# PSUM placement and ring depth of the transposed probability blocks in the attention stage

A Trainium2 kernel in raw Bass, reviewed for correctness before it was run.

## The reference

~~~python
import numpy as np
import jax
import jax.numpy as jnp
def _softmax(x, axis=-1):
    return jax.nn.softmax(x, axis=axis)
def _gelu(x):
    return jax.nn.gelu(x, approximate=True)
def _silu(x):
    return jax.nn.silu(x)
def _sigmoid(x):
    return jax.nn.sigmoid(x)
def _layernorm(x, axis=-1, eps=1e-05):
    m = jnp.mean(x, axis=axis, keepdims=True)
    v = jnp.var(x, axis=axis, keepdims=True)
    return (x - m) / jnp.sqrt(v + eps)
def _scatter_add(tgt, idx, src, axis=0):
    return tgt.at[idx].add(src)
def _segment_sum(src, seg, n):
    return jax.ops.segment_sum(src, seg, n)
kernel_name = 'mk_gnn_resnorm_d4_gnn_r8_581206'
def setup_inputs(seed: int=0):
    np.random.seed(seed)
    _w = jnp.asarray
    def _rec_inputs():
        import jax
        import jax.numpy as jnp
        _gk = jax.random.key(seed)
        x = -0.0002117 + 1 * jax.random.normal(jax.random.fold_in(_gk, 1), (1250, 512), jnp.float32)
        src = jax.random.randint(jax.random.fold_in(_gk, 2), (40000,), 0, 1250, jnp.int32)
        dst = jnp.minimum((1250 * jax.random.uniform(jax.random.fold_in(_gk, 3), (40000,)) ** 2.0).astype(jnp.int32), 9999)
        _o = jnp.argsort(dst, stable=True)
        src = src[_o]
        dst = dst[_o]
        edge_attr_128 = -5.16925e-05 + 1.00005 * jax.random.normal(jax.random.fold_in(_gk, 11), (40000, 128), jnp.float32)
        edge_weight = jax.random.uniform(jax.random.fold_in(_gk, 13), (40000,), jnp.float32, 0.0, 0.999996)
        return (x, src, dst, edge_attr_128, edge_weight)
    x, src, dst, edge_attr_128, edge_weight = _rec_inputs()
    def _L0_gnn_setup():
        import jax, jax.numpy as jnp
        import numpy as np
        N = 6250
        IN_CH = 512
        OUT_CH = 512
        DEG = 32
        E = N * DEG
        key = jax.random.key(seed)
        kx, kwc, kwn, kb, ke = jax.random.split(key, 5)
        x = jax.random.normal(kx, (N, IN_CH), dtype=jnp.float32)
        bound = 1.0 / np.sqrt(IN_CH)
        wc = jax.random.uniform(kwc, (IN_CH, OUT_CH), minval=-bound, maxval=bound, dtype=jnp.float32)
        wn = jax.random.uniform(kwn, (IN_CH, OUT_CH), minval=-bound, maxval=bound, dtype=jnp.float32)
        bias = jax.random.uniform(kb, (OUT_CH,), minval=-bound, maxval=bound, dtype=jnp.float32)
        src = jnp.repeat(jnp.arange(N, dtype=jnp.int64), DEG)
        dst = jax.random.randint(ke, (E,), 0, N, dtype=jnp.int64)
        edge_index = jnp.stack([src, dst], axis=0)
        return {'x': x, 'wc': wc, 'wn': wn, 'bias': bias, 'edge_index': edge_index}
    _L0_gnn_all = _L0_gnn_setup()
    _L0_gnn_in = {k: v for k, v in _L0_gnn_all.items() if k in ('wc', 'wn', 'bias')}
    del _L0_gnn_all
    def _L1_gnn_setup():
        import jax, jax.numpy as jnp
        import numpy as np
        D = 512
        H = 8
        DH = D // H
        F = 256
        L = 2
        N = 2500
        E = 40000
        EPS = 1e-05
        def _xavier(key, shape):
            fan_out, fan_in = (shape[-2], shape[-1])
            lim = float(np.sqrt(6.0 / (fan_in + fan_out)))
            return jax.random.uniform(key, shape, jnp.float32, -lim, lim)
        def _batchnorm(x, g, b):
            mu = jnp.mean(x, axis=0)
            var = jnp.mean(jnp.square(x - mu), axis=0)
            return (x - mu) * jax.lax.rsqrt(var + EPS) * g + b
        def _layernorm(x, g, b):
            mu = jnp.mean(x, axis=-1, keepdims=True)
            var = jnp.mean(jnp.square(x - mu), axis=-1, keepdims=True)
            return (x - mu) * jax.lax.rsqrt(var + EPS) * g + b
        key = jax.random.key(seed)
        ks = jax.random.split(key, 12)
        src = jax.random.normal(ks[0], (N, D), jnp.float32)
        edge_index = jax.random.randint(ks[1], (2, E), 0, N)
        return {'src': src, 'edge_index': edge_index, 'Wq': _xavier(ks[2], (L, D, D)), 'bq': jnp.zeros((L, D), jnp.float32), 'Wk': _xavier(ks[3], (L, D, D)), 'Wv': _xavier(ks[4], (L, D, D)), 'Wo': _xavier(ks[5], (L, D, D)), 'bo': jnp.zeros((L, D), jnp.float32), 'W1': _xavier(ks[6], (L, F, D)), 'b1': jnp.zeros((L, F), jnp.float32), 'W2': _xavier(ks[7], (L, D, F)), 'b2': jnp.zeros((L, D), jnp.float32), 'g1': jnp.ones((L, D), jnp.float32), 'beta1': jnp.zeros((L, D), jnp.float32), 'g2': jnp.ones((L, D), jnp.float32), 'beta2': jnp.zeros((L, D), jnp.float32), 'ln_g': jnp.ones((D,), jnp.float32), 'ln_b': jnp.zeros((D,), jnp.float32)}
    _L1_gnn_all = _L1_gnn_setup()
    _L1_gnn_in = {k: v for k, v in _L1_gnn_all.items() if k in ('Wq', 'bq', 'Wk', 'Wv', 'Wo', 'bo', 'W1', 'b1', 'W2', 'b2', 'g1', 'beta1', 'g2', 'beta2', 'ln_g', 'ln_b')}
    del _L1_gnn_all
    def _L2_gnn_setup():
        import jax, jax.numpy as jnp
        import numpy as np
        N = 1250
        E = 20000
        D_IN = 512
        D_OUT = 512
        key = jax.random.key(seed)
        k1, k2, k3, k4, k5 = jax.random.split(key, 5)
        x = jax.random.normal(k1, (N, D_IN), dtype=jnp.float32)
        edge_index = jax.random.randint(k2, (2, E), 0, N, dtype=jnp.int64)
        edge_attr = jax.random.uniform(k3, (E,), dtype=jnp.float32)
        W = jax.random.normal(k4, (D_IN, D_OUT), dtype=jnp.float32) * 0.05
        b = jax.random.normal(k5, (D_OUT,), dtype=jnp.float32) * 0.05
        return {'x': x, 'edge_index': edge_index, 'edge_attr': edge_attr, 'W': W, 'b': b}
    _L2_gnn_all = _L2_gnn_setup()
    _L2_gnn_in = {k: v for k, v in _L2_gnn_all.items() if k in ('W', 'b')}
    del _L2_gnn_all
    def _L3_gnn_setup():
        import jax, jax.numpy as jnp
        import numpy as np
        LN_EPS = 1e-05
        def layer_norm(x, g, b):
            m = jnp.mean(x, axis=-1, keepdims=True)
            v = jnp.mean(jnp.square(x - m), axis=-1, keepdims=True)
            return (x - m) * jax.lax.rsqrt(v + LN_EPS) * g + b
        key = jax.random.key(seed)
        ks = jax.random.split(key, 16)
        N, E, D, ED = (6250, 100000, 512, 128)
        s = lambda k, shape, fan: (jax.random.normal(k, shape, jnp.float32) * (1.0 / np.sqrt(fan))).astype(jnp.float32)
        return {'node_feats': jax.random.normal(ks[0], (N, D), jnp.float32), 'edge_index': jax.random.randint(ks[1], (2, E), 0, N, jnp.int64), 'edge_attr': jax.random.normal(ks[2], (E, ED), jnp.float32), 'W_edge': s(ks[3], (ED, D), ED), 'b_edge': jnp.zeros((D,), jnp.float32), 'eps': jnp.zeros((), jnp.float32), 'W1': s(ks[4], (D, 2 * D), D), 'b1': jnp.zeros((2 * D,), jnp.float32), 'g1': jnp.ones((2 * D,), jnp.float32), 'be1': jnp.zeros((2 * D,), jnp.float32), 'W2': s(ks[5], (2 * D, D), 2 * D), 'b2': jnp.zeros((D,), jnp.float32), 'g2': jnp.ones((D,), jnp.float32), 'be2': jnp.zeros((D,), jnp.float32), 'gA': jnp.ones((D,), jnp.float32), 'bA': jnp.zeros((D,), jnp.float32), 'M1': s(ks[6], (D, 2 * D), D), 'M2': s(ks[7], (2 * D, D), 2 * D), 'gB': jnp.ones((D,), jnp.float32), 'bB': jnp.zeros((D,), jnp.float32)}
    _L3_gnn_all = _L3_gnn_setup()
    _L3_gnn_in = {k: v for k, v in _L3_gnn_all.items() if k in ('W_edge', 'b_edge', 'eps', 'W1', 'b1', 'g1', 'be1', 'W2', 'b2', 'g2', 'be2', 'gA', 'bA', 'M1', 'M2', 'gB', 'bB')}
    del _L3_gnn_all
    return {'x': x, 'src': src, 'dst': dst, 'edge_attr_128': edge_attr_128, 'edge_weight': edge_weight, 'L0_gnn_wc': _L0_gnn_in['wc'], 'L0_gnn_wn': _L0_gnn_in['wn'], 'L0_gnn_bias': _L0_gnn_in['bias'], 'L1_gnn_Wq': _L1_gnn_in['Wq'], 'L1_gnn_bq': _L1_gnn_in['bq'], 'L1_gnn_Wk': _L1_gnn_in['Wk'], 'L1_gnn_Wv': _L1_gnn_in['Wv'], 'L1_gnn_Wo': _L1_gnn_in['Wo'], 'L1_gnn_bo': _L1_gnn_in['bo'], 'L1_gnn_W1': _L1_gnn_in['W1'], 'L1_gnn_b1': _L1_gnn_in['b1'], 'L1_gnn_W2': _L1_gnn_in['W2'], 'L1_gnn_b2': _L1_gnn_in['b2'], 'L1_gnn_g1': _L1_gnn_in['g1'], 'L1_gnn_beta1': _L1_gnn_in['beta1'], 'L1_gnn_g2': _L1_gnn_in['g2'], 'L1_gnn_beta2': _L1_gnn_in['beta2'], 'L1_gnn_ln_g': _L1_gnn_in['ln_g'], 'L1_gnn_ln_b': _L1_gnn_in['ln_b'], 'L2_gnn_W': _L2_gnn_in['W'], 'L2_gnn_b': _L2_gnn_in['b'], 'L3_gnn_W_edge': _L3_gnn_in['W_edge'], 'L3_gnn_b_edge': _L3_gnn_in['b_edge'], 'L3_gnn_eps': _L3_gnn_in['eps'], 'L3_gnn_W1': _L3_gnn_in['W1'], 'L3_gnn_b1': _L3_gnn_in['b1'], 'L3_gnn_g1': _L3_gnn_in['g1'], 'L3_gnn_be1': _L3_gnn_in['be1'], 'L3_gnn_W2': _L3_gnn_in['W2'], 'L3_gnn_b2': _L3_gnn_in['b2'], 'L3_gnn_g2': _L3_gnn_in['g2'], 'L3_gnn_be2': _L3_gnn_in['be2'], 'L3_gnn_gA': _L3_gnn_in['gA'], 'L3_gnn_bA': _L3_gnn_in['bA'], 'L3_gnn_M1': _L3_gnn_in['M1'], 'L3_gnn_M2': _L3_gnn_in['M2'], 'L3_gnn_gB': _L3_gnn_in['gB'], 'L3_gnn_bB': _L3_gnn_in['bB']}
def reference(x, src, dst, edge_attr_128, edge_weight, L0_gnn_wc, L0_gnn_wn, L0_gnn_bias, L1_gnn_Wq, L1_gnn_bq, L1_gnn_Wk, L1_gnn_Wv, L1_gnn_Wo, L1_gnn_bo, L1_gnn_W1, L1_gnn_b1, L1_gnn_W2, L1_gnn_b2, L1_gnn_g1, L1_gnn_beta1, L1_gnn_g2, L1_gnn_beta2, L1_gnn_ln_g, L1_gnn_ln_b, L2_gnn_W, L2_gnn_b, L3_gnn_W_edge, L3_gnn_b_edge, L3_gnn_eps, L3_gnn_W1, L3_gnn_b1, L3_gnn_g1, L3_gnn_be1, L3_gnn_W2, L3_gnn_b2, L3_gnn_g2, L3_gnn_be2, L3_gnn_gA, L3_gnn_bA, L3_gnn_M1, L3_gnn_M2, L3_gnn_gB, L3_gnn_bB):
    import jax
    import jax.numpy as jnp
    def _L0_gnn_ref(x, wc, wn, bias, edge_index):
        import jax, jax.numpy as jnp
        import numpy as np
        N = 6250
        IN_CH = 512
        OUT_CH = 512
        DEG = 32
        E = N * DEG
        alpha = x @ wc
        beta = x @ wn
        src, dst = (edge_index[0], edge_index[1])
        sums = jax.ops.segment_sum(beta[dst], src, num_segments=x.shape[0])
        counts = jax.ops.segment_sum(jnp.ones_like(src, dtype=beta.dtype), src, num_segments=x.shape[0])
        gamma = sums / counts[:, None]
        return alpha + gamma + bias
    def _L1_gnn_ref(src, edge_index, Wq, bq, Wk, Wv, Wo, bo, W1, b1, W2, b2, g1, beta1, g2, beta2, ln_g, ln_b):
        import jax, jax.numpy as jnp
        import numpy as np
        D = 512
        H = 8
        DH = D // H
        F = 256
        L = 2
        N = 2500
        E = 40000
        EPS = 1e-05
        def _xavier(key, shape):
            fan_out, fan_in = (shape[-2], shape[-1])
            lim = float(np.sqrt(6.0 / (fan_in + fan_out)))
            return jax.random.uniform(key, shape, jnp.float32, -lim, lim)
        def _batchnorm(x, g, b):
            mu = jnp.mean(x, axis=0)
            var = jnp.mean(jnp.square(x - mu), axis=0)
            return (x - mu) * jax.lax.rsqrt(var + EPS) * g + b
        def _layernorm(x, g, b):
            mu = jnp.mean(x, axis=-1, keepdims=True)
            var = jnp.mean(jnp.square(x - mu), axis=-1, keepdims=True)
            return (x - mu) * jax.lax.rsqrt(var + EPS) * g + b
        n = src.shape[0]
        scaling = float(DH) ** (-0.5)
        tgt = edge_index[1]
        srcidx = edge_index[0]
        x = src
        for l in range(L):
            q = ((x @ Wq[l].T + bq[l]) * scaling).reshape(n, H, DH)
            k = (x @ Wk[l].T).reshape(n, H, DH)
            v = (x @ Wv[l].T).reshape(n, H, DH)
            scores = jnp.einsum('ehd,ehd->eh', q[tgt], k[srcidx])
            m = jax.ops.segment_max(scores, tgt, num_segments=n)
            p = jnp.exp(scores - m[tgt])
            s = jax.ops.segment_sum(p, tgt, num_segments=n)
            w = p / (s[tgt] + 1e-16)
            agg = jax.ops.segment_sum(w[:, :, None] * v[srcidx], tgt, num_segments=n)
            attn = agg.reshape(n, D) @ Wo[l].T + bo[l]
            x = _batchnorm(x + attn, g1[l], beta1[l])
            ff = jax.nn.relu(x @ W1[l].T + b1[l]) @ W2[l].T + b2[l]
            x = _batchnorm(x + ff, g2[l], beta2[l])
        return _layernorm(x, ln_g, ln_b)
    def _L2_gnn_ref(x, edge_index, edge_attr, W, b):
        import jax, jax.numpy as jnp
        import numpy as np
        N = 1250
        E = 20000
        D_IN = 512
        D_OUT = 512
        n = x.shape[0]
        row, col = (edge_index[0], edge_index[1])
        loop = jnp.arange(n, dtype=edge_index.dtype)
        row_f = jnp.concatenate([row, loop])
        col_f = jnp.concatenate([col, loop])
        ew = jnp.concatenate([edge_attr, jnp.ones((n,), dtype=edge_attr.dtype)])
        deg = jax.ops.segment_sum(ew, col_f, num_segments=n)
        dinv = jnp.where(deg > 0, jax.lax.rsqrt(deg), 0.0)
        norm = dinv[row_f] * ew * dinv[col_f]
        h = x @ W
        msg = h[row_f] * norm[:, None]
        out = jax.ops.segment_sum(msg, col_f, num_segments=n)
        return out + b
    def _L3_gnn_ref(node_feats, edge_index, edge_attr, W_edge, b_edge, eps, W1, b1, g1, be1, W2, b2, g2, be2, gA, bA, M1, M2, gB, bB):
        import jax, jax.numpy as jnp
        import numpy as np
        LN_EPS = 1e-05
        def layer_norm(x, g, b):
            m = jnp.mean(x, axis=-1, keepdims=True)
            v = jnp.mean(jnp.square(x - m), axis=-1, keepdims=True)
            return (x - m) * jax.lax.rsqrt(v + LN_EPS) * g + b
        N = node_feats.shape[0]
        src, dst = (edge_index[0], edge_index[1])
        edge_emb = edge_attr @ W_edge + b_edge
        msg = jax.nn.relu(node_feats[src] + edge_emb)
        aggr = jax.ops.segment_sum(msg, dst, num_segments=N)
        h = (1.0 + eps) * node_feats + aggr
        h = jax.nn.gelu(layer_norm(h @ W1 + b1, g1, be1), approximate=False)
        h = jax.nn.gelu(layer_norm(h @ W2 + b2, g2, be2), approximate=False)
        h = layer_norm(node_feats + h, gA, bA)
        m = jax.nn.gelu(h @ M1, approximate=False) @ M2
        return layer_norm(h + m, gB, bB)
    edge_index = jnp.stack([src, dst])
    x = _layernorm(x + _L0_gnn_ref(x, L0_gnn_wc, L0_gnn_wn, L0_gnn_bias, edge_index), axis=-1)
    x = _layernorm(x + _L1_gnn_ref(x, edge_index, L1_gnn_Wq, L1_gnn_bq, L1_gnn_Wk, L1_gnn_Wv, L1_gnn_Wo, L1_gnn_bo, L1_gnn_W1, L1_gnn_b1, L1_gnn_W2, L1_gnn_b2, L1_gnn_g1, L1_gnn_beta1, L1_gnn_g2, L1_gnn_beta2, L1_gnn_ln_g, L1_gnn_ln_b), axis=-1)
    x = _layernorm(x + _L2_gnn_ref(x, edge_index, edge_weight, L2_gnn_W, L2_gnn_b), axis=-1)
    x = _layernorm(x + _L3_gnn_ref(x, edge_index, edge_attr_128, L3_gnn_W_edge, L3_gnn_b_edge, L3_gnn_eps, L3_gnn_W1, L3_gnn_b1, L3_gnn_g1, L3_gnn_be1, L3_gnn_W2, L3_gnn_b2, L3_gnn_g2, L3_gnn_be2, L3_gnn_gA, L3_gnn_bA, L3_gnn_M1, L3_gnn_M2, L3_gnn_gB, L3_gnn_bB), axis=-1)
    return x
_drawn_inputs = setup_inputs
def setup_inputs(seed=0):
    import zlib
    import numpy as np
    out = dict(_drawn_inputs(seed))
    spreads = {'L1_gnn_bq': (0.0, 0.344),
     'L1_gnn_bo': (0.0, 2.0),
     'L1_gnn_b1': (0.0, 0.276),
     'L1_gnn_b2': (0.0, 2.0),
     'L1_gnn_g1': (1.0, 0.2),
     'L1_gnn_beta1': (0.0, 0.1),
     'L1_gnn_g2': (1.0, 0.2),
     'L1_gnn_beta2': (0.0, 0.1),
     'L1_gnn_ln_g': (1.0, 0.2),
     'L1_gnn_ln_b': (0.0, 0.1),
     'L3_gnn_b_edge': (0.0, 0.275),
     'L3_gnn_b1': (0.0, 2.0),
     'L3_gnn_g1': (1.0, 0.2),
     'L3_gnn_be1': (0.0, 0.1),
     'L3_gnn_b2': (0.0, 0.1),
     'L3_gnn_g2': (1.0, 0.2),
     'L3_gnn_be2': (0.0, 0.1),
     'L3_gnn_gA': (1.0, 0.2),
     'L3_gnn_bA': (0.0, 0.1),
     'L3_gnn_gB': (1.0, 0.2),
     'L3_gnn_bB': (0.0, 0.1)}
    factors = {'L0_gnn_bias': 3.191}
    for name, (base, spread) in spreads.items():
        noise = np.random.default_rng([zlib.crc32(name.encode()), seed]).standard_normal(out[name].shape)
        drawn = base * np.exp(spread * noise) if base else spread * noise
        out[name] = jnp.asarray(drawn.astype(out[name].dtype))
    for name, factor in factors.items():
        out[name] = (out[name] * factor).astype(out[name].dtype)
    return out
~~~

## The kernel before

This version failed with a data race:

~~~text
PsumBankConflict: PSUM bank conflict (core 0): Activation READ(bank) and the earlier PE WRITE(bank) both use PSUM bank 5, partitions 0-31, and nothing orders them: the earlier instruction is PE instruction #4247 and engine Activation is only synchronized with PE instructions through #4244. Two engines may not access one 2048-byte PSUM bank within the same 32-partition quadrant at the same time, reads included and whether or not their bytes overlap (here partitions 0-127 on PE and 0-127 on Activation): the bank is one single-ported RAM per partition and the hardware does not arbitrate. On trn2 the NEFF runs to completion and NRT reports TRAINIUM_NC_ERROR_TYPE_PSUM_COLLISION (NRT_EXEC_COMPLETED_WITH_ERR, code 1004), a colliding read can return corrupted data and a colliding Activation or DVE write is mostly dropped; measured for every pairing of a PE write, an Activation read or write and a DVE read or write in one block, clean across quadrants and across banks. Order the two with a semaphore wait, or put them on different banks. (neuron-cc's scheduler fences such pairs, in a pass concourse does not run; Tile serializes the accesses to each PSUM bank.)
Prior Instruction I-4348 :  PE Matmult out=[dt.float32@bank_set+2944:[[4096, 128], [1, 128]]] in=[dt.float32@ident_49_set:[[128, 128], [1, 128]], dt.float32@p_3458_set+896:[[3840, 128], [1, 128]]] start_tensor_calc=True stop_tensor_calc=True is_transpose=True tile_size=(128, 128) tile_position=(0, 0) 
[cut]
~~~

Parts that the change does not touch are left out, as marked.

~~~python
import collections
import concourse.bass as bass
from concourse import mybir
F32 = mybir.dt.float32
F32R = mybir.dt.float32r
F16 = mybir.dt.float16
BF16 = mybir.dt.bfloat16
I32 = mybir.dt.int32
U32 = mybir.dt.uint32
U16 = mybir.dt.uint16
ALU = mybir.AluOpType
ACT = mybir.ActivationFunctionType
AX = mybir.AxisListType.X
P = 128
N = 1250
D = 512
E = 40000
NB = -(-N // P)
NP = NB * P
KC = D // P
EC = 320
EP = E // EC
assert EP * EC == E and EP <= P
GT = 4
GE = GT * P
REC = 4
C3 = 417
W3 = 3 * C3
WIDE = (0, C3, 2 * C3)
NK3 = 3 * NB
NG = -(-((E + NK3 * (P - 1)) // P + NB * (GT - 1)) // (2 * GT)) * 2
NG3 = -(-(E // GE + NK3) // 2) * 2
NT, NT3 = NG * GT, NG3 * GT
TC = 4
TP = NT3 // TC
assert TP * TC == NT3 and TP <= P and NT <= 512
H = 8
DH = D // H
HP = H // 2
FF = 256
LAYERS = 2
ED = 128
D2 = 2 * D
EPS = 1e-5
BATCHES = ((0, 4), (4, 8), (8, NB))
ARENA, ARENA_END = 16512, 229344
NEVER = -2.0 ** 100
BOUND = 2.0 ** 64
class Steps:
    def __init__(self, nc, eng, sem):
        self.sem, self.eng, self.n = nc.alloc_semaphore(sem) if isinstance(sem, str) else sem, eng, 0
    def mark(self, ins):
        ins.then_inc(self.sem, 1)
        self.n += 1
        return self.n
    def then(self, ins):
        self.eng.wait_ge(self.sem, self.mark(ins))
class Region:
# ... lines 59 to 61 left out
    def take(self, name, shape, dt):
# ... lines 63 to 69 left out
        assert self.at <= self.end, (name, self.at, self.end)
        return t
class Norm:
    def __init__(self, nc, r, name, n, pieces=3):
# ... lines 74 to 87 left out
    def affine(self, dve, me, b, rows, gain, shift):
        me.then(dve.scalar_tensor_tensor(rows, rows, self.mean_var[:, b, 0:1], gain, ALU.subtract, ALU.mult))
        return dve.scalar_tensor_tensor(rows, rows, self.dev[:, b:b + 1], shift, ALU.mult, ALU.add)
    def apply(self, dve, b, rows):
        return dve.tensor_scalar(rows, rows, self.mean_var[:, b, 0:1], self.dev[:, b:b + 1], ALU.subtract, ALU.mult)
def gate(eng, sem, value, passed):
    eng.wait_ge(sem, value)
    eng.sem_inc(passed, 1)
def last_rows(b):
    return min(P, N - b * P)
def row_of(vector):
    return vector.rearrange("(o n) -> o n", o=1).to_broadcast([P, vector.shape[0]])
IDENT_MADE, TRIANGLE_MADE, ROWS_MADE, TILE_OF_MADE, PADS_MADE = 4, 5, 9, 11, 12
def constants(pool, k, made):
# ... lines 102 to 125 left out
MOVED = (0, 1, 3)
def value_of(value):
    return lambda k, high, low, c: k.rec[0:EP, bass.ds(c, 1), value:value + 1].rearrange("p c w -> p (c w)")
PARTS_OF = (value_of(0), value_of(1), value_of(3),
            lambda k, high, low, c: high[0:EP, bass.ds(c, 1)].bitcast(F32), lambda k, high, low, c: low[0:EP, bass.ds(c, 1)].bitcast(F32))
BY_DVE = ((list(enumerate(PARTS_OF))[0:1]), (list(enumerate(PARTS_OF))[0:2]))
BY_ACT = ((list(enumerate(PARTS_OF))[1:]), (list(enumerate(PARTS_OF))[2:]))
ACC_BY_ACT, BY_DVE_LAST = 20, 5
PARTS = 5
SHOTS, PAIRS = 8, 4
assert EC % SHOTS == 0
BLOCK = 256
def sort_edges(nc, k, a):
    S = nc.alloc_semaphore
# ... lines 140 to 192 left out
    DENSE, FIRST_DENSE, FIRST_SCANS = 3, 4, 10
    rounds = EC // SHOTS
    def dense_bank(n):
        return n % DENSE if n < FIRST_DENSE else (n + 1) % 2
    with nc.Block() as block:
        T, OFF, TOT, GRP, GS, M = range(6)
# ... lines 199 to 227 left out
        def _(dve):
            me = Steps(nc, dve, "sort_dve")
            def row(j):
                return small[:, j, :]
            dve.memset(dst_i[:], NP).then_inc(cleared, 1)
            dve.memset(src_i[:], 0).then_inc(cleared, 1)
# ... lines 234 to 356 left out
            def each(row):
                return row.unsqueeze(1).to_broadcast([P, TC, NK3])
            tile = k.tile_of[:].unsqueeze(2).to_broadcast([P, TC, NK3])
            me.mark(dve.tensor_tensor(chosen[:], each(first_tile[:]), tile, ALU.is_le))
# ... lines 361 to 386 left out
        def _(pe):
# ... lines 388 to 397 left out
            def sum_terms(first, end):
                for b in range(first, end):
                    pe.wait_ge(terms_made, b + 1)
                    m = pe.matmul(ps_pos, k.ident[:], prefix[:, b, :], start=(b == 0), stop=(b == NK3 - 1))
                return m
            def no_columns(start):
                for q in range(PARTS):
                    m = pe.matmul(ps_p[:, q, :], zeros[:, 0:P // 2].bitcast(BF16), zeros[:, 0:NT3 // 2].bitcast(BF16), start=start, stop=not start)
                return m
            pe.wait_ge(made, TRIANGLE_MADE)
            pe.wait_ge(x_loaded, 32)
# ... lines 409 to 525 left out
def edge_matrices(nc, k):
    S = nc.alloc_semaphore
# ... lines 528 to 534 left out
    with nc.Block() as block:
        @block.vector
        def _(dve):
            def build(g, u):
                def of_tiles(values):
                    return values[:, bass.ds(g * GT, GT)].unsqueeze(1).to_broadcast([P, P, GT])
                dve.tensor_tensor(hot_dst[:, u], k.row_of_each[:], of_tiles(k.slot3_dst), ALU.is_equal).then_inc(hots_built, 1)
                for j in range(GT):
# ... lines 543 to 594 left out
class Features:
    def __init__(self, nc, k, a):
        S = nc.alloc_semaphore
# ... lines 598 to 604 left out
    def gather(self, pool, first, groups, turn, l=None):
        k, ids, rows, parts = self.k, self.ids, self.rows, self.parts
        def of(n, a_layer):
            return n if l is None else l * a_layer + n
        def load(g):
            for j in range(GT):
# ... lines 611 to 629 left out
LAYER_GROUPS = 42
ATTEND_GROUPS = 34
FIRST_GROUPS = NG - LAYERS * LAYER_GROUPS
assert FIRST_GROUPS % 2 == 0 and LAYER_GROUPS % 2 == 0 and ATTEND_GROUPS % 2 == 0
def layer0(nc, k, features):
    S = nc.alloc_semaphore
# ... lines 636 to 639 left out
    GAMMAS, COUNTED = 6, 2
    ROWS = 3
# ... lines 642 to 747 left out
            norm.invert(dve, me)
            for b in range(NB):
                norm.apply(dve, b, y[:, b, :]).then_inc(x1_ready, 1)
            dve.wait_ge(logs_masked, NB)
        @block.sync
        def _(sp):
            for s in range(NB):
                sp.wait_ge(at_copied, s + 1)
                sp.dma_start(k.at_dram[:, :, s, :].rearrange("b p n -> p b n"),
                             at_rows[:, s % ROWS, :].rearrange("p (b n) -> p b n", n=P)).then_inc(at_stored[s % ROWS], 16)
            for b in range(NB):
                sp.wait_ge(x1_ready, b + 1)
                sp.dma_start(k.x1_dram[b * P:(b + 1) * P, :], y[:, b, :]).then_inc(x1_stored, 16)
            sp.wait_ge(x1_stored, 16 * NB)
def exact(pe, to, left, right, chunks, arrive=None):
    for n, c in enumerate(chunks):
        if arrive:
            arrive(c)
        pe.matmul(to, left(0, c), right(0, c), start=(n == 0), stop=False)
        pe.matmul(to, left(0, c), right(1, c), start=False, stop=False)
        m = pe.matmul(to, left(1, c), right(0, c), start=False, stop=(n == len(chunks) - 1))
    return m
def turned(pe, k, bank, rows, j, n):
    for o in range(n):
        t = pe.transpose(k.bank[:, bank, o * P:(o + 1) * P], rows[:, o, j * P:(j + 1) * P], k.ident[:])
    return t
EVEN = ((0, C3 + 1), (C3 + 1, C3 + 1), (2 * C3 + 2, C3 - 1))
W3E = EVEN[2][0] + EVEN[2][1]
def project(nc, k, a, l, at):
    S = at.sem
    w_loaded, w_turned, w_high, w_low = at.w_loaded, S("wqkv_turned"), S("wqkv_high"), S("wqkv_low")
    x_high_made, x_low_made = S("px_high_made"), S("px_low_made")
    v_loaded, v_turned, v_ready = S("vectors_loaded"), S("vectors_turned"), S("vectors_ready")
    q_done, k_done, val_done = S("q_done"), S("k_done"), S("v_done")
    q_copied, k_copied, v_high_made, v_low_made = S("q_copied"), S("k_copied"), S("v_high_made"), S("v_low_made")
    bq_scaled = S("bq_scaled")
    split, saved = S("qk_split"), S("qk_saved")
    r = Region(nc, at.temps, k.tail - 4 * KC * NP)
    high, low = r.take("qk_high", [P, 2, NP], F32R), r.take("qk_low", [P, 2, NP], F32R)
    x_high, x_low = r.take("px_high", [P, KC, NP], F32R), r.take("px_low", [P, KC, NP], F32R)
    r_rows_a = r.at
    assert r_rows_a == at.wq_at
    rows_a = at.wq_rows
    w_a = Region(nc, at.wq_at + 4 * KC * D, k.tail - 4 * KC * NP).take("wqkv_a", [P, 2, KC, D], F32R)
    r = Region(nc, at.val_start, at.temps)
    rows_b, w_b = r.take("wqkv_rows_b", [P, KC, D], F32), r.take("wqkv_b", [P, 2, KC, D], F32R)
    whole = r.take("qk_whole", [P, 2, NP], F32)
    x = (x_high, x_low)
    rows, w_in = (rows_a, rows_b, rows_a), (w_b, w_a, w_a)
    at.tiles(at.temps, r_rows_a)
    with nc.Block() as block:
        @block.sync
        def _(sp):
            if l == 0:
                at.load_w(sp, rows_a, 0)
            at.load_w(sp, rows_b, 1)
            row = 0
            for v, n in ((a.L1_gnn_bq, KC), (a.L1_gnn_bo, KC), (a.L1_gnn_g1, KC), (a.L1_gnn_beta1, KC), (a.L1_gnn_b1, FF // P),
                         (a.L1_gnn_b2, KC), (a.L1_gnn_g2, KC), (a.L1_gnn_beta2, KC)):
                sp.dma_start(at.vec_rows[row:row + n, :], v[bass.ds(l, 1), :].rearrange("l (c p) -> (l c) p", p=P)).then_inc(v_loaded, 16)
                row += n
            sp.wait_ge(w_turned, KC)
            at.load_w(sp, rows_a, 2)
            for n in range(2 * HP):
                sp.wait_ge(split, n + 1)
                sp.dma_start(k.qk_dram[2 * (n // HP), n % HP], high[:, n % 2, :].bitcast(F32)).then_inc(saved, 16)
                sp.dma_start(k.qk_dram[2 * (n // HP) + 1, n % HP], low[:, n % 2, :].bitcast(F32)).then_inc(saved, 16)
                sp.wait_ge(saved, 32 * (n + 1))
            sp.wait_ge(w_turned, 3 * KC)
            at.load_tiles(sp, 0)
        @block.tensor
        def _(pe):
            def turn(j):
                pe.wait_ge(w_loaded[j], 16)
                for c in range(KC):
                    n = j * KC + c
                    if n >= 2:
                        pe.wait_ge(w_low, n - 1)
                    turned(pe, k, n % 2, rows[j], c, KC).then_inc(w_turned, 1)
            turn(0)
            turn(1)
            pe.wait_ge(v_loaded, 16 * 8)
            pe.transpose(k.bank[:, 7, 0:at.NV], at.vec_rows[0:at.NV, :], k.ident[0:at.NV, 0:at.NV]).then_inc(v_turned, 1)
            pe.wait_ge(x_low_made, KC)
            n = 0
            for j, done in ((0, q_done), (1, k_done)):
                pe.wait_ge(w_low, (j + 1) * KC)
                for o in range(KC):
                    for at0, wide in EVEN:
                        if n >= 4:
                            m4 = n - 4
                            pe.wait_ge(q_copied if m4 < 12 else k_copied, m4 % 12 + 1)
                        exact(pe, k.bank[:, 2 + n % 4, 0:wide], lambda q, i: w_in[j][:, q, i, o * P:(o + 1) * P],
                              lambda q, i: x[q][:, i, at0:at0 + wide], range(KC)).then_inc(done, 1)
                        n += 1
            turn(2)
            pe.wait_ge(w_low, 3 * KC)
            pe.wait_ge(k_copied, 12)
            for b in range(NB):
                if b >= 4:
                    pe.wait_ge(v_low_made, 2 * (b - 3))
                exact(pe, k.bank[:, 2 + b % 4, :], lambda q, i: x[q][:, i, b * P:(b + 1) * P],
                      lambda q, i: w_in[2][:, q, i, :], range(KC)).then_inc(val_done, 1)
        @block.scalar
        def _(act):
            def high_part(j, c):
                act.wait_ge(w_turned, j * KC + c + 1)
                act.copy(w_in[j][:, 0, c, :], k.bank[:, (j * KC + c) % 2, :]).then_inc(w_high, 1)
            for i in range(KC):
                act.copy(x_high[:, i, :], k.x1t[:, i, :]).then_inc(x_high_made, 1)
                high_part(0, i)
            for c in range(KC):
                high_part(1, c)
            act.wait_ge(bq_scaled, 1)
            for n in range(12):
                act.wait_ge(q_done, n + 1)
                if n % 3 == 0 and n >= 6:
                    act.wait_ge(split, n // 3 - 1)
                at0, wide = EVEN[n % 3]
                act.activation(whole[:, n // 3 % 2, at0:at0 + wide], k.bank[:, 2 + n % 4, 0:wide], ACT.Identity,
                               bias=at.bq[:, n // 3:n // 3 + 1], scale=DH ** -0.5).then_inc(q_copied, 1)
            for n in range(12):
                act.wait_ge(k_done, n + 1)
                if n % 3 == 0:
                    act.wait_ge(split, n // 3 + 3)
                at0, wide = EVEN[n % 3]
                act.copy(whole[:, n // 3 % 2, at0:at0 + wide], k.bank[:, 2 + n % 4, 0:wide]).then_inc(k_copied, 1)
            for c in range(KC):
                high_part(2, c)
            act.wait_ge(split, 2 * HP)
            for b in range(NB):
                act.wait_ge(val_done, b + 1)
                for u in range(2):
                    act.copy(at.val_high(u)[:, :, b, :], k.bank[:, 2 + b % 4, :].rearrange("p (h u d) -> p h u d", u=2, d=DH)[:, :, u, :]).then_inc(v_high_made, 1)
        @block.vector
        def _(dve):
            me = Steps(nc, dve, at.sem("project_dve"))
            def low_part(j, c):
                n = j * KC + c
                dve.wait_ge(w_high, n + 1)
                dve.tensor_tensor(w_in[j][:, 1, c, :], k.bank[:, n % 2, :], w_in[j][:, 0, c, :].bitcast(F32), ALU.subtract).then_inc(w_low, 1)
            me.then(dve.memset(whole[:, :, W3E:NP], 0.0))
            for i in range(KC):
                dve.wait_ge(x_high_made, i + 1)
                dve.tensor_tensor(x_low[:, i, :], k.x1t[:, i, :], x_high[:, i, :].bitcast(F32), ALU.subtract).then_inc(x_low_made, 1)
                low_part(0, i)
            for c in range(KC):
                low_part(1, c)
            dve.wait_ge(v_turned, 1)
            dve.tensor_copy(at.vec[:], k.bank[:, 7, 0:at.NV]).then_inc(v_ready, 1)
            dve.wait_ge(v_ready, 1)
            dve.tensor_scalar(at.bq[:], at.vec[:, 0:KC], DH ** -0.5, None, ALU.mult).then_inc(bq_scaled, 1)
            for n in range(2 * HP):
                dve.wait_ge(q_copied if n < HP else k_copied, 3 * (n % HP) + 3)
                if n >= 2:
                    dve.wait_ge(saved, 32 * (n - 1))
                me.then(dve.tensor_copy(high[:, n % 2, :], whole[:, n % 2, :]))
                dve.tensor_tensor(low[:, n % 2, :], whole[:, n % 2, :], high[:, n % 2, :].bitcast(F32), ALU.subtract).then_inc(split, 1)
            for c in range(KC):
                low_part(2, c)
            for b in range(NB):
                dve.wait_ge(v_high_made, 2 * b + 2)
                for u in range(2):
                    dve.tensor_tensor(at.val_low(u)[:, :, b, :], k.bank[:, 2 + b % 4, :].rearrange("p (h u d) -> p h u d", u=2, d=DH)[:, :, u, :],
                                      at.val_high(u)[:, :, b, :].bitcast(F32), ALU.subtract).then_inc(v_low_made, 1)
BLOCKS = H * NB
THIRD = EVEN[0][1]
SCORES = 3 * THIRD
HALF = NB // 2
def score_plan():
    plan = []
    for n in range(BLOCKS):
        p = (n - (2 * NB + 5)) // (2 * NB)
        if n >= 2 * NB + 5 and (n - (2 * NB + 5)) % (2 * NB) == 0:
            plan.append(("spread", p))
        plan.append(("scores", n))
    plan.append(("spread", HP - 1))
    return plan
def attend(nc, k, a, l, at, features):
    S = at.sem
    loaded, keys, queries, queries_low = at.loaded, at.keys, at.queries, at.queries_low
    scored, taken, exp_done = S("scored"), S("scores_taken"), S("exp_done")
    pads_zeroed, turned, high_made, low_made = S("p_pads_zeroed"), S("p_turned"), S("p_high_made"), S("p_low_made")
    half_done, rest_copied, batch_added = S("pv_half_done"), S("pv_rest_copied"), S("pv_batch_added")
    inv_ready, pair_done = S("inv_ready"), S("pair_done")
    r = Region(nc, at.tiles_end, at.low_tiles_start)
    AHEAD = 3
    p = r.take("p", [P, AHEAD, NP], F32)
    p_high = r.take("pt_high", [P, 3, HALF, 2 * P], F32R)
    p_low = Region(nc, at.low_tiles_end, k.tail - 4 * KC * NP).take("pt_low", [P, 3, HALF, 2 * P], F32R)
    rest = r.take("pv_rest", [P, 2 * P], F32)
    bound = r.take("bound", [P, 4], F32)
    sums, inv = r.take("sums", [P, 2, NB, 2], F32), r.take("inv_s", [P, 2, NB, 2], F32)
    features.places(r, "1", ATTEND_GROUPS)
    flat = k.bank[:].rearrange("p b n -> p (b n)")
    plan = score_plan()
    place = {item: i for i, item in enumerate(plan)}
    steps = BLOCKS + 2
    def thirds(rows):
        return rows[:, 0:SCORES].rearrange("p (c n) -> p c n", n=THIRD)
    UNITS = 3
    def unit(i):
        return flat[:, 4 * 512 + i % UNITS * HALF * P:4 * 512 + (i % UNITS + 1) * HALF * P]
    def batch_rows(m):
        h, at0 = m // HALF, m % HALF * 2 * P
        v0 = DH * (h % 2)
        return v0, DH - v0, at.agg[v0:v0 + DH, h // 2, at0:at0 + 2 * P], slice(m % 2 * 2 * P, (m % 2 + 1) * 2 * P)
    at.wo_rows_at(at.val_start + 4 * NB * P * (H - 3))
    spread_all = Region(nc, at.val_start + 4 * NB * P, at.temps).take("inv_spread", [P, HP, NB, P], F32)
    def spread_inv(pair):
        return spread_all[:, pair, :, :]
    with nc.Block() as block:
        @block.gpsimd
        def _(pool):
            features.gather(pool, FIRST_GROUPS, ATTEND_GROUPS, 2, l)
        @block.sync
        def _(sp):
            for h in range(1, H):
                if h >= 2:
                    sp.wait_ge(scored, place["scores", (h - 1) * NB - 1] + 1)
                at.load_tiles(sp, h)
            sp.wait_ge(half_done, 2 * HALF * (H - 1))
            at.load_wo(sp, 0)
        @block.tensor
        def _(pe):
            def scores(n):
                h, b = n // NB, n % NB
                u = h % 2
                if b == 0:
                    for j in range(6):
                        pe.wait_ge(loaded[u][j], 16 * (h // 2 + 1))
                i = place["scores", n]
                if i:
                    pe.wait_ge(taken, i)
                for c in range(3):
                    at0 = c * THIRD
                    to = k.bank[:, c, 0:THIRD]
                    pe.matmul(to, queries[:, u, b * P:(b + 1) * P], keys[:, u, at0:at0 + THIRD], start=True, stop=False)
                    m = pe.matmul(to, queries_low[:, u, b * P:(b + 1) * P], keys[:, u, at0:at0 + THIRD], start=False, stop=True)
                m.then_inc(scored, 1)
            def spread(pair):
                pe.wait_ge(inv_ready, pair + 1)
                pe.wait_ge(taken, place["spread", pair])
                for b in range(NB):
                    t = pe.transpose(flat[:, b * P:(b + 1) * P], spread_inv(pair)[:, b, :], k.ident[:])
                t.then_inc(scored, 1)
            def turn(n, u):
                if u == 0:
                    pe.wait_ge(exp_done, n + 1)
                i = 2 * n + u
                if i >= UNITS:
                    pe.wait_ge(low_made, i - UNITS + 1)
                for j in range(HALF):
                    t = pe.transpose(unit(i)[:, j * P:(j + 1) * P], p[:, n % AHEAD, (u * HALF + j) * P:(u * HALF + j + 1) * P], k.ident[:])
                t.then_inc(turned, 1)
            def values(m, u):
                h = m // HALF
                pe.wait_ge(low_made, 2 * (2 * m + 1) + u + 1)
                if u == 0 and m:
                    pe.wait_ge(batch_added, m)
                to = k.bank[:, 3, m % 2 * 2 * P:(m % 2 + 1) * 2 * P]
                for j in range(HALF):
                    v, slot = at.val[:, h, u * HALF + j, :], (2 * m + u) % 3
                    pe.matmul(to, v, p_high[:, slot, j, :], start=(u == 0 and j == 0), stop=False)
                    x = pe.matmul(to, v, p_low[:, slot, j, :], start=False, stop=(u == 1 and j == HALF - 1))
                x.then_inc(half_done, 1)
            following = iter(plan)
            for item in range(AHEAD):
                scores(next(following)[1])
            for n in range(steps):
                if n < BLOCKS:
                    turn(n, 0)
                if n + AHEAD < BLOCKS:
                    kind, i = next(following)
                    if kind == "spread":
                        spread(i)
                        kind, i = next(following)
                if n >= 2:
                    values((n - 2) // 2, n % 2)
                if n < BLOCKS:
                    turn(n, 1)
                if n + AHEAD < BLOCKS:
                    scores(i)
            spread(HP - 1)
        @block.scalar
        def _(act):
            def exp(n):
                act.wait_ge(taken, place["scores", n] + 1)
                if n == 0:
                    act.wait_ge(pads_zeroed, 1)
                rows = p[:, n % AHEAD, 0:SCORES]
                act.activation(rows, rows, ACT.Exp, bias=bound[:, n % 4:n % 4 + 1], scale=-1.0,
                               accum_out=sums[:, n // (2 * NB) % 2, n % NB, n // NB % 2:n // NB % 2 + 1]).then_inc(exp_done, 1)
            def high_part(n, u):
                act.wait_ge(turned, 2 * n + u + 1)
                made = 2 * (n // 2) + u
                if n % 2 == 0 and made >= 3:
                    act.wait_ge(half_done, made - 2)
                act.copy(p_high[:, made % 3, :, n % 2 * P:(n % 2 + 1) * P], unit(2 * n + u).rearrange("p (j n) -> p j n", n=P)).then_inc(high_made, 1)
            def copy_rest(m):
                act.wait_ge(half_done, 2 * m + 2)
                if m:
                    act.wait_ge(batch_added, m)
                v0, s0, _, columns = batch_rows(m)
                act.copy(rest[v0:v0 + DH, :], k.bank[s0:s0 + DH, 3, columns]).then_inc(rest_copied, 1)
            exp(0)
            exp(1)
            for n in range(steps):
                if n < BLOCKS:
                    high_part(n, 0)
                if n >= 3 and n % 2 == 1:
                    copy_rest((n - 3) // 2)
                if n < BLOCKS:
                    high_part(n, 1)
                if n + 2 < BLOCKS:
                    exp(n + 2)
        @block.vector
        def _(dve):
            me = Steps(nc, dve, at.sem("attend_dve"))
            def take(n):
                i = place["scores", n]
                dve.wait_ge(scored, i + 1)
                if n >= AHEAD:
                    dve.wait_ge(turned, 2 * (n - AHEAD) + 2)
                dve.tensor_tensor_reduce(out=thirds(p[:, n % AHEAD, :]), in0=k.bank[:, 0:3, 0:THIRD], in1=thirds(k.log_counts[:, n % NB, :]),
                                         scale=-1.0, scalar=-NEVER / 2, op0=ALU.add, op1=ALU.min, accum_out=bound[:, n % 4:n % 4 + 1]).then_inc(taken, 1)
            def low_part(n, u):
                dve.wait_ge(high_made, 2 * n + u + 1)
                made, columns = 2 * (n // 2) + u, slice(n % 2 * P, (n % 2 + 1) * P)
                dve.tensor_tensor(p_low[:, made % 3, :, columns], unit(2 * n + u).rearrange("p (j n) -> p j n", n=P),
                                  p_high[:, made % 3, :, columns].bitcast(F32), ALU.subtract).then_inc(low_made, 1)
            def add(m):
                dve.wait_ge(rest_copied, m + 1)
                v0, _, rows, columns = batch_rows(m)
                dve.tensor_tensor(rows, k.bank[v0:v0 + DH, 3, columns], rest[v0:v0 + DH, :], ALU.add).then_inc(batch_added, 1)
            def invert(pair):
                dve.wait_ge(exp_done, 2 * NB * (pair + 1))
                me.then(dve.tensor_scalar(inv[:, pair % 2], sums[:, pair % 2], 1e-16, None, ALU.add))
                me.then(dve.reciprocal(inv[:, pair % 2], inv[:, pair % 2]))
                dve.tensor_copy(spread_inv(pair).rearrange("p b (u d) -> p b u d", u=2), inv[:, pair % 2].unsqueeze(3).to_broadcast([P, NB, 2, DH])).then_inc(inv_ready, 1)
            def divide(pair):
                dve.wait_ge(batch_added, 2 * HALF * (pair + 1))
                i = place["spread", pair]
                dve.wait_ge(scored, i + 1)
                rows = at.agg[:, pair, :]
                dve.tensor_tensor(rows, rows, flat[:, 0:NP], ALU.mult).then_inc(taken, 1)
            dve.memset(p[:, :, SCORES:NP], 0.0).then_inc(pads_zeroed, 1)
            following = iter(plan)
            for item in range(AHEAD):
                take(next(following)[1])
            for n in range(steps):
                if n + AHEAD < BLOCKS:
                    kind, i = next(following)
                    if kind == "spread":
                        divide(i)
                        kind, i = next(following)
                if n < BLOCKS:
                    low_part(n, 0)
                if n >= 3 and n % 2 == 1:
                    add((n - 3) // 2)
                if n < BLOCKS:
                    low_part(n, 1)
                if n > 1 and n % (2 * NB) == 1:
                    invert(n // (2 * NB) - 1)
                if n + AHEAD < BLOCKS:
                    take(i)
            divide(HP - 1)
def finish_layer(nc, k, a, l, at, features, following):
    S = at.sem
    w_loaded, rows, w_turned, w_copied = at.wo_loaded, at.wo_rows, S("wo12_turned"), S("wo12_copied")
    o_done, o_added, f_done, f_added, h_done, h_copied = S("o_done"), S("o_added"), S("f_done"), S("f_added"), S("h_done"), S("h_copied")
    var_ready, dev_ready, x_ready = S("bn_var_ready"), S("bn_dev_ready"), S("bn_x_ready")
    r = Region(nc, at.wo_rows_end, at.wq_at)
    wo = r.take("wo_in", [P, KC, D], F32)
    w1 = r.take("w1_in", [P, KC, FF], F32)
    w2 = r.take("w2_in", [P, FF // P, D], F32)
    norm = Norm(nc, r, "bn", KC)
    scale, shift = r.take("bn_scale", [P, KC], F32), r.take("bn_shift", [P, KC], F32)
    hid = r.take("hidden", [P, FF // P, NP], F32)
    FP = FF // P
    OTHERS = 4
    features.places(r, "2", LAYER_GROUPS - ATTEND_GROUPS)
    turns = [(0, c, KC, wo[:, c, :]) for c in range(KC)] + [(1, c, FP, w1[:, c, :]) for c in range(KC)] + [(2, c, KC, w2[:, c, :]) for c in range(FP)]
    with nc.Block() as block:
        @block.gpsimd
        def _(pool):
            features.gather(pool, FIRST_GROUPS + ATTEND_GROUPS, LAYER_GROUPS - ATTEND_GROUPS, 3, l)
        @block.sync
        def _(sp):
            for j in (1, 2):
                at.load_wo(sp, j)
            if following:
                following.load_w(sp, following.wq_rows, 0)
        @block.tensor
        def _(pe):
            def turn(first, end):
                for n, (j, c, o, to) in list(enumerate(turns))[first:end]:
                    if c == 0:
                        pe.wait_ge(w_loaded[j], 16)
                    if n >= 2:
                        pe.wait_ge(w_copied, n - 1)
                    turned(pe, k, n % 2, rows[j], c, o).then_inc(w_turned, 1)
            def product(w, x, inputs, outputs, done, free, arrive=None, others=None):
# ... lines 1151 to 1217 left out
def layer_state(nc, k, a, l):
    at = Names()
    def sem(name):
        return nc.alloc_semaphore(f"{name}_{l}")
# ... lines 1222 to 1269 left out
    at.load_w = load_w
    return at
def layer1(nc, k, a, features):
    states = [layer_state(nc, k, a, l) for l in range(LAYERS)]
# ... lines 1274 to 1277 left out
def layer2(nc, k, a):
    S = nc.alloc_semaphore
    TILES = 2
# ... lines 1281 to 1478 left out
WHOLE = 0
XRING = 4
def is_whole(u, j):
    return u == 0 and j == WHOLE
def lowered(u, j):
    return sum(not is_whole(v, i) for v in range(u + 1) for i in range(GT if v < u else j + 1))
PAIR = lowered(1, GT - 1)
def edge_messages(nc, k, a):
    S = nc.alloc_semaphore
# ... lines 1488 to 1506 left out
    with nc.Block() as block:
# ... lines 1508 to 1615 left out
        def _(dve):
            def lower(g, u, j):
                if is_whole(u, j):
                    return
                dve.wait_ge(relu_done, g * GT + j + 1)
                dve.scalar_tensor_tensor(low[:, u, j, :], msg[:, j, :], 0.0, high[:, u, j, :].bitcast(F32), ALU.max, ALU.subtract).then_inc(low_done, 1)
# ... lines 1622 to 1660 left out
def widen(nc, k, a):
    S = nc.alloc_semaphore
# ... lines 1663 to 1799 left out
def finish_model(nc, k, a, out):
    S = nc.alloc_semaphore
# ... lines 1802 to 1812 left out
    NPIECES = 2 * KC
    FIRST, SECOND = ((0, 2), (2, 4), (4, 6), (6, 8), (8, NB)), ((0, 2), (2, 4), (4, 6), (6, 8), (8, 9), (9, NB))
# ... lines 1815 to 1833 left out
    WB = 4 * 2 * 2 * KC * P
# ... lines 1835 to 1840 left out
    def turned_rows(b):
        return ht[b // 4][:, b % 4]
    pieces = [(batch, o) for batch in range(len(BATCHES)) for o in range(NPIECES)]
    TURNS, RING = (2, 3), (4, 5, 6, 7, 0, 1)
# ... lines 1845 to 1859 left out
    with nc.Block() as block:
# ... lines 1861 to 2005 left out
        def _(dve):
# ... lines 2007 to 2023 left out
            def second_norm(which, span, step):
# ... lines 2025 to 2032 left out
                if not which:
                    dve.scalar_tensor_tensor(offset[:, first:end], norm.mean_var[:, first:end, 0], -1.0, norm.dev[:, first:end],
                                             ALU.mult, ALU.mult).then_inc(offset_ready, 1)
                    return
                for b in range(first, end):
                    norm.apply(dve, b, y[:, b, :]).then_inc(result[1], 1)
# ... lines 2039 to 2066 left out
def program(nc, a, out):
    Region.times.clear()
    k = Names()
    k.at_dram = nc.dram_tensor("at_dram", (NB, P, NB, P), F32).ap()
    k.table_dram = nc.dram_tensor("table_dram", (NP, D), F32).ap()
    k.qk_dram = nc.dram_tensor("qk_dram", (4, HP, P, NP), F32).ap()
    k.features_dram = nc.dram_tensor("features_dram", (NG, P, 2 * GT * ED), F32).ap()
    k.x1_dram = nc.dram_tensor("x1_dram", (NP, D), F32).ap()
    k.bank = nc.alloc_psum_tensor("bank", [P, 8, 512], F32)
# ... lines 2076 to 2133 left out
    finish_model(nc, k, a, out)
    return k
_INS = ["x", "src", "dst", "edge_attr_128", "edge_weight", "L0_gnn_wc", "L0_gnn_wn", "L0_gnn_bias",
        "L1_gnn_Wq", "L1_gnn_bq", "L1_gnn_Wk", "L1_gnn_Wv", "L1_gnn_Wo", "L1_gnn_bo", "L1_gnn_W1", "L1_gnn_b1",
# ... lines 2138 to 2141 left out
def kernel(**inputs):
# ... lines 2143 to 2147 left out
    for name in _INS:
# ... lines 2149 to 2151 left out
        a.__dict__[name] = nc.dram_tensor(f"in_{name}", array.shape, mybir.dt.from_np(array.dtype), kind="ExternalInput").ap()
    out = nc.dram_tensor("out_0", (N, D), F32, kind="ExternalOutput").ap()
    program(nc, a, out)
    return run_bass_kernel_spmd(nc, [arrays], core_ids=[0]).results[0]["out_0"]
~~~

## The change

The attention stage transposes each block of softmax numerators on TensorE in two halves of five 128-column pieces, and ScalarE and VectorE split each half into a high and a low part. The change gives each half a pair of whole PSUM banks, 4–5 or 6–7, and runs a ring of two such units in place of three packed ones. TensorE can then fill one unit while the other two engines read the other, with no bank shared between units.

~~~diff
--- before.py
+++ after.py
@@ -944,11 +944,11 @@
     place = {item: i for i, item in enumerate(plan)}
     steps = BLOCKS + 2
     def thirds(rows):
         return rows[:, 0:SCORES].rearrange("p (c n) -> p c n", n=THIRD)
-    UNITS = 3
+    UNITS = 2
     def unit(i):
-        return flat[:, 4 * 512 + i % UNITS * HALF * P:4 * 512 + (i % UNITS + 1) * HALF * P]
+        return flat[:, (4 + i % UNITS * 2) * 512:(4 + i % UNITS * 2) * 512 + HALF * P]
     def batch_rows(m):
         h, at0 = m // HALF, m % HALF * 2 * P
         v0 = DH * (h % 2)
         return v0, DH - v0, at.agg[v0:v0 + DH, h // 2, at0:at0 + 2 * P], slice(m % 2 * 2 * P, (m % 2 + 1) * 2 * P)
~~~

## The check

The check is the build for the chip, then a run in the instruction-level simulator with its race detector on. The run must end, and the outputs must be finite and agree with the reference within bounds. The ways it can end:

A. it passes
B. a data race: two accesses to the same memory (SBUF, PSUM or DRAM) that nothing orders, a PSUM bank conflict among them
C. a semaphore race: a wait that different increments can meet, or an increment or clear that is not ordered with a wait and can change what the wait sees
D. deadlock or hang: instructions wait on each other for ever, whether the build finds the cycle, the simulator stops, or the run times out
E. NaN or inf turns up in an output or on the way
F. wrong values: finite, but they differ from the reference by more than the check allows
G. a read of memory that was never written or still holds another tile's data, or an access out of bounds
H. the build refuses the kernel: no space, an operand or instruction that the hardware rules do not allow, or a check of the builder such as low-precision accumulation
I. the chip stops the program with an error

## The review, before the run

**Unit banks.** `HALF * P` is 640 columns. The old units began at columns 2048, 2688 and 3328, so units 0 and 1 shared bank 5, and units 1 and 2 shared bank 6. The new start is `(4 + i % UNITS * 2) * 512`, so unit 0 is 2048–2687 (banks 4, 5) and unit 1 is 3072–3711 (banks 6, 7). The end is below 4096. The five transposes start at offsets 0, 128, 256, 384 and 512, so none crosses a bank. The reads cover exactly the 640 columns written. The Trainium skill's PSUM page forbids two engines in one bank and quadrant even at disjoint bytes. With disjoint bank pairs, only reuse of the same unit remains.

**Reuse of a unit.** `turn` waits `low_made >= i - UNITS + 1`, now `i - 1`, so low parts 0..i-2 are finished. `low_part` waits on `high_made`, so ScalarE's read of unit i-2 is over too. ScalarE reads unit i only after `turned`, which follows that wait, so it cannot meet VectorE's read of unit i-2. ScalarE on unit i+1 and VectorE on unit i use different pairs.

**Deadlock from the shallower ring.** This is the main doubt.
- `turn(n,0)` needs `low_part(n-1,0)`, and `turn(n,1)` needs `low_part(n-1,1)`. Both are in VectorE's previous step.
- `high_part(n-1,1)` with n-1 even waits `half_done >= made - 2`, which is n-2. That is met by the `values` call of PE step n-1, issued before `turn(n-1,1)`.
- At an odd step 2m+3, `add(m)` sits between the two low parts. It needs `copy_rest(m)`, which needs `values(m,1)`, issued before `turn(2m+3,1)`. No cycle.
- Steps 0–4 by hand: waits of 1 and 2 at step 1, 3 and 4 at step 2, 5 and 6 at step 3, and 7 for `turn(4,0)`. Each is supplied by the step before.
- At step 22, `spread(0)` needs `inv_ready` 1 (VectorE step 21) and `taken` 25 (`take(24)`, step 21). `divide(0)` needs `batch_added` 10 (`add(9)`, step 21). `scores(25)` then waits for `taken` 26, which `divide` gives.
- At the tail, steps 80 and 81 make no turns. `values(39,·)`, `copy_rest(39)`, `add(39)`, `invert(3)`, `spread(3)` and `divide(3)` all find their counts.

**Other PSUM.** In bank 3, `values(m+1,0)` waits `batch_added` m+1, after both reads of batch m. The `start` that clears the bank's bits harms no open sum. In banks 0–2, every `scores` or `spread` waits for all earlier `taken`. ScalarE does not touch them here.

**SBUF rings.** The three slots of `p_high` and `p_low` are released by `half_done >= made - 2`, which covers value index made-3 in the same slot. `p` is rewritten after `turned >= 2*(n-3)+2`. `bound` has four slots, and its old reader is finished by that same wait. `spread_inv(pair)` overwrites the V tiles of head pair+1 only after `add` shows them consumed. None of these depends on `UNITS`.

**Uninitialised reads.** `p` columns 1254–1279 are zeroed under `pads_zeroed`, and the `spread` source is fully written.

**Semaphores.** `turned`, `high_made`, `low_made`, `half_done`, `taken` and `scored` each have one producing engine, in count order.

**Numerics.** The same values move through different columns. Rows with no edges give zero times 1e16, which stays finite.

**Least trust.** The reported transpose writes column 2944 from `p` offset 896. This matches unit 1, piece 2, of the first block. The earlier run therefore exercised almost none of the attention loop and nothing after it. `finish_layer`, layer 2, the edge messages and the final stage are largely elided, so a fault there would show only now. The visible stages (`project`, `copy_rest`/`add`) serialise ScalarE and VectorE bank by bank, so the packed units look like an isolated lapse.

Chances: A 77%, B 8%, C 1%, D 3%, E 2%, F 5%, G 2%, H 1%, I 1%.

Forecast: A

## The result

The version passed the check. It also gave the right result on a Trainium2 chip.

## Why

**What the earlier run shows.** The failed version wrote `bank_set+2944` from `p` offset 896. Column 2944 lies in bank 5 and is piece 2 of old unit 1 (2688 + 256). The three pieces of that unit in bank 5 start at 2688, 2816 and 2944, so the named write is the last of them there.

Old unit 0 covered columns 2048–2687 and also reached into bank 5. In block 0, ScalarE's `high_part` on unit 0 waits only for the last transpose of unit 0. Nothing kept TensorE from filling unit 1 during that read.

**Placement after the change.** `(4 + i % UNITS * 2) * 512` puts unit 0 at 2048–2687 (banks 4, 5) and unit 1 at 3072–3711 (banks 6, 7). The units share no bank. Scores and spreads use banks 0–2, and the value sums use bank 3.

Small slips, by arithmetic and not run:
- Keeping `UNITS = 3` with the new start would put the third unit at column 4096, past the end of the eight banks.
- Dropping the factor 2 would start unit 1 at 2560, inside unit 0's columns.

**Reuse of a unit.** Only units an even number apart now share banks, the nearest being two apart. `pe.wait_ge(low_made, i - UNITS + 1)` becomes a wait for `i - 1`, so VectorE has finished unit i-2. ScalarE has finished it too, because `low_part` waits for `high_made` first. The wait is written with `UNITS` and so moved with the ring depth. Had it stayed at `i - 2`, VectorE could still be reading unit i-2 while TensorE overwrote it (not run).

**No deadlock from the shallower ring.**
- `turn(n, 0)` needs 2n-1 low parts and `turn(n, 1)` needs 2n. These are VectorE's two low parts of step n-1.
- The strictest `half_done` wait of ScalarE behind them is for n-2: `made - 2` in `high_part` with u = 1 when n-1 is even, and `2 * m + 2` in `copy_rest` when n-1 is odd. TensorE's `values` call in step n-1 brings the count to n-2 and stands before `turn(n - 1, 1)`.
- On even steps that still make turns, `values` itself needs 2n-1 low parts, the same count that `turn(n, 0)` has just waited for.
- In step 22, `spread(0)` stands before `turn(22, 1)` and needs `taken` 25 and `inv_ready` 1, both given by VectorE's step 21. `scores(25)` then needs `taken` 26, which `divide(0)` gives.

**Bank 3.** `values(m + 1, 0)` waits for `batch_added` m+1. `add` in turn waits for `rest_copied`, so both readers of batch m are done. The Trainium skill's PSUM page says that the first matmul of a group clears the written-bits of the whole bank in the quadrants it touches. Here no other sum is open when it does.

**SBUF slots.** `p_high` and `p_low` are freed by `half_done`, and `p` by `turned`. Neither depends on `UNITS`.

**What stays unsettled.** Placement and ring depth changed together, and no run separates them. The report implicates the shared bank. Three bank pairs would need six banks, and only four are left, so the smaller depth follows from the placement. The cost in time is not shown. The parts of the kernel that are left out above are covered only by the pass and the chip run.

## On a chip

A simulator pass with the race detector shows that no unordered accesses were found in that run, but it does not by itself show the chip's arithmetic: the Trainium skill's ScalarE page measures `exp` up to 165 ULP off, and whether the simulator models that is not shown. The right result on a Trainium2 chip closes this for the run that was made; how many inputs were tried there is not shown.

## The review in hindsight

The forecast was right. What decided it was the check of reuse of the same unit, the one PSUM hazard that the disjoint bank pairs left in the ring, "`turn` waits `low_made >= i - UNITS + 1`, now `i - 1`", together with the deadlock trace showing that each such count is supplied by the step before.

One inference was thinner than it looked: "This matches unit 1, piece 2, of the first block." Column 2944 and `p` offset 896 do not single out block 0. Both `(2 * n + 1) % 3` and `n % AHEAD` depend only on n modulo 3, so blocks 3, 6 and so on give the same pair.

The instruction numbers settle the block within the loop. ScalarE was synchronised through #4244 and the write was #4247. In block 0, `turn(0, 1)` follows `turn(0, 0)` with no instruction between, so the third transpose is three later. From n = 2 on, the ten matmuls of `values` stand between the two. The conclusion that little of the attention loop had run was therefore correct, but the offsets alone did not carry it.

## What to carry to other kernels

When a PSUM ring holds units that are not a whole number of banks, compute the first and last bank of each unit: neighbours that share a bank can conflict even at disjoint columns, when two engines use them with nothing to order them. When such a ring is padded to whole banks and made shallower, check that the last unit still ends inside PSUM, and that the reuse wait is written with the ring depth. Then retrace the waits across engines with real counts, because a shallower ring makes the producer wait for later consumer steps.
